# A change to a kernel

A Trainium2 kernel in raw Bass. Each change is traced through the code before it is run; then its result is given, and at the end why.

## The inputs

From the reference program:

~~~python
kernel_name = 'mk_lm_tower_d1_tok_ids256_r4_e03eda'
~~~

The reference program's inputs, by name, type and shape:

~~~text
x: int32 [4, 512]
mask_BSS_b0_1: bool [4, 512, 512]
fside_BSS_rel_dist: float32 [4, 512, 512]
L0_tok_atom_embed: float32 [100, 64]
L0_tok_neighbor_embed: float32 [100, 64]
L0_tok_w_rd: float32 [64]
L0_tok_w1: float32 [128, 64]
L0_tok_b1: float32 [64]
L0_tok_gamma: float32 [64]
L0_tok_beta: float32 [64]
L0_tok_w2: float32 [64, 64]
L0_tok_b2: float32 [64]
L0_attn_pos_phases: float32 [4096, 32]
L0_attn_window_deltas: float32 [5]
L0_attn_mc_w: float32 [64, 64]
L0_attn_mc_b: float32 [64]
L0_attn_hop_w1: float32 [96, 64]
L0_attn_hop_b1: float32 [64]
L0_attn_hop_w2: float32 [64, 132]
L0_attn_hop_b2: float32 [132]
L0_attn_cpe_w: float32 [64, 32]
L0_attn_cpe_b: float32 [32]
L0_attn_ve_w: float32 [64, 64]
L0_attn_ve_b: float32 [64]
L0_attn_kce_w: float32 [64, 64]
L0_attn_kce_b: float32 [64]
L0_attn_ksk_w1: float32 [128, 64]
L0_attn_ksk_b1: float32 [64]
L0_attn_ksk_w2: float32 [64, 32]
L0_attn_ksk_b2: float32 [32]
L0_attn_sg_w1: float32 [64, 32]
L0_attn_sg_b1: float32 [32]
L0_attn_sg_w2: float32 [32, 1]
L0_attn_sg_b2: float32 [1]
L0_attn_ln_g: float32 [64]
L0_attn_ln_b: float32 [64]
L0_attn_out_w: float32 [64, 64]
L0_attn_out_b: float32 [64]
L0_ffn_Wg: float32 [64, 8]
L0_ffn_bg: float32 [8]
L0_ffn_W1: float32 [8, 64, 128]
L0_ffn_b1: float32 [8, 128]
L0_ffn_W2: float32 [8, 128, 64]
L0_ffn_b2: float32 [8, 64]
~~~

## The kernel

This version passes the check below. Parts that the changes do not touch are left out, as marked.

~~~python
from contextlib import ExitStack
import numpy as np
import concourse.bass as bass
from concourse import mybir
F32 = mybir.dt.float32
F32R = mybir.dt.float32r
BF16 = mybir.dt.bfloat16
U8 = mybir.dt.uint8
I8 = mybir.dt.int8
I32 = mybir.dt.int32
ALU = mybir.AluOpType
ACT = mybir.ActivationFunctionType
AX_X = mybir.AxisListType.X
P = 128
B, L, D = 4, 512, 64
NG, NH_ = 2, 2
NC = L // P
ATOMS = 100
PH, H, W = 32, 4, 5
E, HID = 8, 128
SGH = 32
EPS = 1e-5
BIG = 2.0 ** 100
PI = float(np.float32(np.pi))
TWO_PI = 6.283185
C1 = 6.28125
C2 = float(2 * np.pi - 6.28125)
ROUND = 1.5 * 2.0 ** 23
# ... lines 29 to 34 stand in the diff
FOLD = [("pp_tok", P, NC * PH), ("deltas", P, W), ("kce_T_bd", P, P), ("ksk1c_bd", P, P), ("ksk1c_dup", D, P),
        ("kce_b", D, 1), ("ksk_b1", P, 1), ("vk_bd", P, VK), ("vk_b", P, VK), ("ln_g", P, 1), ("out_bd", P, P),
# ... lines 37 to 43 stand in the diff
ORDER = ("T0 T0 T0 T1 T0 T1 T0 T1 T0 T0 T1 W0 T1 P0 T1 P0 T1 P0 Q0 P0 P0 Q0 P1 Q0 Q0 P1 Q0 Q0 Q0 Q0 P1 C0 "
         "P1 P1 C0 Q1 C0 Q1 C0 C0 Q1 C0 Q1 Q1 Q1 Q1 Q1 C0 C0 C0 C1 C1 C1 C1 C1 X0 C1 X0 C1 C1 C1 X0 X1 X0 "
         "X0 X1 X0 X0 X0 X0 X0 X0 X0 X0 X0 X0 X1 X0 X0 X1 X0 X0 X0 X0 X1 X1 X1 X0 X0 X0 X1 X1 X1 X1 X1 X1 "
         "X1 X1 X1 X1 X1 X1 X1 X1 X1 X1 X1").split()
def follow(stages):
    running = {}
    for name in ORDER:
        if name not in running:
            running[name] = stages[name[0]](int(name[1]))
        next(running[name])
def offsets(table):
    at, out = 0, {}
    for name, rows, cols in table:
        out[name] = (rows, at, at + cols)
        at += cols
    return out, at
def tower(nc, ids, dist, mask, early, folded, late, ffn, mrows, out):
# ... lines 61 to 64 left out
    with ExitStack() as ctx:
        def sb(name, shape, dt=F32):
            return ctx.enter_context(nc.sbuf_tensor(name, shape, dt))
        def sem(name):
            return ctx.enter_context(nc.semaphore(name))
        bank = [ctx.enter_context(nc.psum_tensor(f"bank{i}", [P, 512], F32)) for i in range(8)]
        early_sb = sb("early_sb", [P, early_n])
        late_sb = sb("late_sb", [P, late_n])
        ffn_sb = sb("ffn_sb", [P, ffn_n])
        fold_sb = sb("fold_sb", [P, fold_n])
# ... lines 75 to 82 stand in the diff
        tables = sb("tables", [ATOMS, 2 * D])
        half_pi = sb("half_pi", [P, 1])
        wk_bd = sb("wk_bd", [P, P])
        ksk_bias = sb("ksk_bias", [P, 1])
        outw_g = sb("outw_g", [P, P])
        row_bias = sb("row_bias", [P, D])
        NA = NC * PH + W
# ... lines 90 to 94 left out
        half_turn = sb("half_turn", [P, NC, PH])
# ... lines 96 to 100 left out
        onehot = sb("onehot", [ATOMS, B * L])
        neigh = sb("neigh", [P, B, NC, D])
        dist_sb = sb("dist_sb", [P, B, NC, L])
        mask_in = sb("mask_in", [P, B, NC, L // 4], I32)
        mask_sb = mask_in[:, :, :, :].bitcast(U8)
        sq = sb("sq", [P, 8, D + 1])
        sq_c = sb("sq_c", [P, L])
        h = sb("h", [P, NG, NC, NH_, D])
        hc = sb("hc", [P, NC, NH_, D])
        x = sb("x", [P, NG, NC, NH_, D])
# ... lines 111 to 119 left out
        proj = sb("proj", [P, 5, L])
        x_t, cx, hop_g, ksk_g, sg_g = [proj[0:n, i] for i, n in enumerate((P, P, P, P, 2 * SGH))]
        vk = sb("vk", [P, NG, NC, VK])
        vk_flat = vk[:, 1].rearrange("p c k -> p (c k)")
        f_t, hn = vk_flat[:, 0:L], vk_flat[:, L:2 * L].rearrange("p (c f d) -> p c f d", f=NH_, d=D)
        kph = sb("kph", [P, NG, 2, 8, PH])
        kph_abs = sb("kph_abs", [P, 2, 8, PH])
        zg = sb("zg", [P, NG, 40])
        tg = sb("tg", [P, NG, 40])
        gate = sb("gate", [P, NG, 8])
        gsum = sb("gsum", [P, NG, 8])
# ... lines 131 to 135 left out
        gcr = sb("gcr", [P, NG, 8])
        phi = sb("phi", [P, 32])
        mag = sb("mag", [P, 32])
        thn = sb("thn", [P, 8, H * PH])
        thn_flat = thn[:, :, :].rearrange("p t q -> p (t q)")
        h1_t = thn_flat[:, L:2 * L]
        q_sc = sb("q_sc", [P, 2, 8, H * PH])
        ids_sb = q_sc[0:B, 0, 0:4, :].rearrange("p t l -> p (t l)").bitcast(I32)
        ids_bf = thn_flat[0:B, 0:L // 2].bitcast(BF16)
        pick_bf = thn_flat[0:B, L // 2:L // 2 + B * ATOMS // 2].bitcast(BF16)
        feat = sb("feat", [P, NG, 2, 8, P])
# ... lines 147 to 153 left out
        t_c = dist_flat[:, 5120:7168].rearrange("p (g t q) -> p g t q", g=NG, t=8)
        th = dist_flat[:, 7168:8192].rearrange("p (t q) -> p t q", t=8)
        h3 = sb("h3", [P, NG, NC, NH_, D])
        xhl = sb("xhl", [P, 8, 2 * D + D // 2], F32R)
        x2 = hc
        xp1 = [sb(f"xp1_{g}", [P, 8 * P], F32R) for g in range(NG)]
        xp2 = [sb(f"xp2_{g}", [D + MASK_ROWS, 8 * P], F32R) for g in range(NG)]
# ... lines 161 to 166 left out
        mrow_lo = mask_flat[0:D + MASK_ROWS, 1024:2048]
        hid = sb("hid", [P, HB, 512])
        y_t = proj[:, 3:5]
        early_in, ids_in, fold_in, late_in, ffn_in = [sem(n + "_in") for n in ("early", "ids", "fold", "late", "ffn")]
# ... lines 171 to 181 stand in the diff
            x2_centred x2_sq xhl_set xp1_mm xp1_set score_mm score_read mask_set xp2_mm xp2_set w1_hi w1_lo
            hid_mm hid_set b2_hi b2_lo y_mm y_copied yt_mm y_set""".split()
        S = {n: sem(n) for n in names}
        hid_bank = (0, 1, 3)
# ... lines 186 to 189 left out
        def bc(t, n):
            return t.unsqueeze(2).broadcast_to([P, t.shape[1], n])
        def bc_rows(t, n):
            return t.unsqueeze(2).broadcast_to([t.shape[0], t.shape[1], n])
        def rows_bc(t, n):
            return t.unsqueeze(1).broadcast_to([P, n, t.shape[1]])
        def b3(i):
            return bank[i][:, :].rearrange("p (t d) -> p t d", d=D)
        def pair(t, c):
            return t[:, c, :, :].rearrange("p f d -> p (f d)")
        def flat(t):
            return t.rearrange("p a b -> p (a b)")
# ... lines 202 to 204 left out
        def _(sp):
# ... lines 206 to 215 left out
            sp.dma_start(late_sb[:, :], late).then_inc(late_in, 16)
# ... lines 217 to 219 left out
            for g in range(NG):
                for k in range(2):
                    sp.wait_ge(S["y_set"], 2 * g + k + 1)
                    for f in range(NH_):
                        sp.dma_start(out[2 * g + f, 2 * k * P:(2 * k + 2) * P].rearrange("(c p) d -> p c d", p=P),
                                     h[:, g, 2 * k:2 * k + 2, f]).then_inc(stored, 16)
# ... lines 226 to 238 stand in the diff
                    pool.wait_ge(dist_in[b], 32)
                    for c in range(NC):
                        diag = mask_sb[:, b, c, c * P:(c + 1) * P].bitcast(I8)
                        nc.gpsimd.affine_select(out=diag, in_=diag, compare_op=ALU.not_equal, fill=0.0, base=0,
                                                pattern=[[-1, P]], channel_multiplier=1).then_inc(S["diag_off"], 1)
# ... lines 244 to 248 left out
                if g == 0:
                    pool.wait_ge(S["trig_set"], 2)
                    for n in range(NG):
                        for f in range(NH_):
                            for k, trig in ((0, ang_cos), (1, ang_sin)):
                                dst = feat[:, n, 1, :, k * PH:(k + 1) * PH].rearrange("p (c f) q -> p c f q", f=2)[:, :, f]
                                nc.gpsimd.tensor_copy(dst, trig[:, 0:NC * PH].rearrange("p (c q) -> p c q", q=PH)
                                                      ).then_inc(S["kang_set"], 1)
                yield
            def project(g):
# ... lines 259 to 265 stand in the diff
                                        ALU.add).then_inc(S["hx_set"], 1)
                yield
                yield
                pool.wait_ge(S["vk_set"], NC * (g + 1))
                pool.wait_ge(S["gate_set"], g + 1)
                gate2 = gate[:, g].rearrange("p (c f) -> p c f", f=2).unsqueeze(3).broadcast_to([P, NC, NH_, D])
# ... lines 272 to 274 left out
            def queries(g):
                yield
                pool.wait_ge(S["center_tanh"], 2 * g + 2)
# ... lines 278 to 280 left out
                nc.gpsimd.tensor_tensor(th[:].rearrange("p (c f) (h q) -> p c (f h) q", f=2, q=PH),
                                        t_c[:, g].rearrange("p (c f) (h q) -> p c (f h) q", f=2, q=PH),
                                        half_turn[:].unsqueeze(2).broadcast_to([P, NC, 2 * H, PH]),
# ... lines 284 to 292 left out
                t3 = th[:, 4:8].rearrange("p t (h q) -> p (t h) q", q=PH)
                pool.wait_ge(S["th_base"], g + 1)
                nc.gpsimd.tensor_tensor(t3, t3, bc(phi[:, 16:32], PH), ALU.add).then_inc(S["th_shifted"], 1)
                yield
                yield
                for k in range(2):
                    pool.wait_ge(S["cos_set"], 2 * g + k + 1)
                    q3 = q_sc[:, 0, 4 * k:4 * k + 4].rearrange("p t (h q) -> p (t h) q", q=PH)
                    pool.wait_ge(S["mag_set"], g + 1)
                    nc.gpsimd.tensor_tensor(q3, q3, bc(mag[:, 16 * k:16 * k + 16], PH), ALU.mult).then_inc(S["q_cos"], 1)
# ... lines 303 to 306 left out
            def weights(g):
                pool.wait_ge(ffn_in, 32)
                mr = slice(D, D + MASK_ROWS)
                pool.wait_ge(S["kang_set"], 8)
                pool.wait_ge(S["b2_hi"], 1)
                nc.gpsimd.tensor_tensor(eb2[mr, D:2 * D], K["e_b2"][mr, :], eb2[mr, 0:D].bitcast(F32),
                                        ALU.subtract).then_inc(S["b2_lo"], 1)
                pool.wait_ge(S["w1_hi"], 2)
                pool.wait_ge(S["b2_lo"], 1)
                nc.gpsimd.tensor_tensor(w1lo[0:D, :], K["e_w1"][0:D, :], w1hi[:].bitcast(F32)[0:D, :],
                                        ALU.subtract).then_inc(S["w1_lo"], 1)
# ... lines 318 to 327 left out
        def _(act):
            def token(g):
                act.wait_ge(S["neigh_mm"], g + 1)
                nc.scalar.copy(neigh[:, 2 * g:2 * g + 2].rearrange("p b c d -> p (b c) d"),
                               b3(5 if g == 0 else 7)).then_inc(S["neigh_set"], 1)
# ... lines 333 to 337 left out
                nc.scalar.copy(h1_t[:, :], bank[4][:, :]).then_inc(S["h1_copied"], 1)
# ... lines 339 to 348 left out
                                     scale=K["gamma"]).then_inc(S["f_set"], 1)
                yield
                act.wait_ge(S["x_centred"], g + 1)
# ... lines 352 to 358 stand in the diff
                                         scale=-1.0).then_inc(S["trig_set"], 1)
                yield
            def project(g):
                act.wait_ge(late_in, 16)
                act.wait_ge(S["xt_mm"], g + 1)
                if g:
                    act.wait_ge(S["vk_mm"], NC * g)
# ... lines 366 to 371 stand in the diff
                nc.scalar.activation(hop_g[:, :], bank[1][:, :], ACT.Gelu, bias=K["hop_b1"]).then_inc(S["hop_set"], 1)
                act.wait_ge(S["sg_mm"], g + 1)
                nc.scalar.activation(sg_g[:, :], bank[2][0:2 * SGH, :], ACT.Gelu,
                                     bias=K["sg_b1"]).then_inc(S["sg_set"], 1)
                yield
                act.wait_ge(S["ksk_mm"], g + 1)
                act.wait_ge(S["fold_set"], 1)
                if g:
                    act.wait_ge(S["st_mm"], g)
                nc.scalar.activation(ksk_g[:, :], bank[2][:, :], ACT.Gelu,
                                     bias=ksk_bias[:, :]).then_inc(S["ksk_set"], 1)
                act.wait_ge(S["zg_set"], g + 1)
                nc.scalar.activation(tg[:, g], zg[:, g], ACT.Tanh, scale=0.5).then_inc(S["tg_set"], 1)
                yield
                act.wait_ge(S["vk_set"], NC * (g + 1))
# ... lines 387 to 398 stand in the diff
                nc.scalar.activation(wexp[:], wexp[:], ACT.Exp).then_inc(S["w_exp"], 1)
                yield
                yield
                act.wait_ge(S["kph_abs_set"], g + 1)
                for k in range(2):
                    for n, src, bias, scale in ((3, kph[:, g, k], None, TWO_PI / 2), (2, kph_abs[:, k], half_pi, -TWO_PI / 2)):
                        ins = nc.scalar.activation(feat[:, g, k, :, n * PH:(n + 1) * PH], src, ACT.Sin, scale=scale,
# ... lines 406 to 423 left out
            def chunks(g):
                for k in range(2):
# ... lines 426 to 428 left out
                    nc.scalar.copy(k_t[:, 2 * k:2 * k + 2].rearrange("p c f i -> p (c f i)"),
                                   bank[4 + k][:, :]).then_inc(S["ktr_set"], 1)
                yield
                for k in range(2):
                    act.wait_ge(S["qtr_mm"], 2 * g + k + 1)
                    nc.scalar.copy(q_t[:, 2 * k:2 * k + 2].rearrange("p c f i -> p (c f i)"),
# ... lines 435 to 444 left out
                nc.scalar.activation(sq_c[:, :], bank[7][:, :], ACT.Square, scale=D ** -0.5).then_inc(S["comb_sq"], 1)
                nc.scalar.copy(cc_t[:, :], bank[7][:, :]).then_inc(S["cct_set"], 1)
                yield
# ... lines 448 to 453 stand in the diff
                nc.scalar.copy(w1lo[D:D + MASK_ROWS, :], mrow_in[D:D + MASK_ROWS, :]).then_inc(S["w1_hi"], 1)
                yield
            def experts(g):
# ... lines 457 to 460 left out
                for k in range(2):
                    act.wait_ge(S["xp1_mm"], 2 * g + k + 1)
                    nc.scalar.copy(xp1[g][:, 512 * k:512 * k + 512], bank[x_bank[g] + k][:, :]).then_inc(S["xp1_set"], 1)
                yield
                for k in range(2):
                    act.wait_ge(S["xp2_mm"], 2 * g + k + 1)
                    nc.scalar.copy(xp2[g][:, 512 * k:512 * k + 512], bank[x_bank[g] + k][0:D + MASK_ROWS, :]).then_inc(S["xp2_set"], 1)
                yield
                def copy_y(k):
# ... lines 470 to 472 left out
                    nc.scalar.copy(y_t[:, k], bank[2][:, :]).then_inc(S["y_copied"], 1)
# ... lines 474 to 487 left out
        def _(pe):
# ... lines 489 to 495 left out
            def token(g):
                if g == 0:
                    pe.wait_ge(S["ids_set"], 2)
                    for n in range(B):
                        nc.tensor.matmul(bank[n][0:ATOMS, :], pick_bf[:, n * ATOMS:(n + 1) * ATOMS], ids_bf[:, :],
                                         start=True, stop=True).then_inc(S["spread_mm"], 1)
                    pe.wait_ge(S["w1_centred"], 2)
                    nc.tensor.matmul(bank[6][0:ATOMS, 0:D], K["atom_T1"], w1ac[:, :], start=True, stop=True)
                    nc.tensor.matmul(bank[6][0:ATOMS, D:2 * D], K["neigh_T"], w1bc[:, :], start=True,
                                     stop=True).then_inc(S["tables_mm"], 1)
                    pe.wait_ge(S["tables_set"], 1)
                    pe.wait_ge(S["onehot_set"], 4)
# ... lines 508 to 511 left out
                mm.then_inc(S["neigh_mm"], 1)
                yield
                pe.wait_ge(S["neigh_set"], g + 1)
                if g:
                    pe.wait_ge(S["h1_copied"], g)
                def rows(f):
                    return bank[4][f * D:(f + 1) * D, :]
                for f in range(NH_):
                    b = 2 * g + f
                    nc.tensor.matmul(rows(f), tables[:, 0:D], onehot[:, b * L:(b + 1) * L], start=True, stop=False,
                                     skip_group_check=True)
                yield
                for j in range(NC):
                    for f in range(NH_):
# ... lines 526 to 528 left out
                        mm = nc.tensor.matmul(rows(f), neigh[:, b, j], dist_sb[:, b, j], start=False,
                                              stop=(j == NC - 1), skip_group_check=True)
# ... lines 531 to 542 left out
                pe.wait_ge(S["f_set"], g) if g else pe.wait_ge(S["neigh_set"], 2)
                for c in range(NC):
                    mm = nc.tensor.transpose(bank[7][:, c * P:(c + 1) * P], pair(hn, c), ident)
# ... lines 546 to 556 left out
            def project(g):
                pe.wait_ge(late_in, 16)
                pe.wait_ge(S["x_set"], g + 1)
                if g:
                    pe.wait_ge(S["gate_read"], g)
                for c in range(NC):
# ... lines 563 to 583 stand in the diff
                    nc.tensor.matmul(bank[1][:, c * 8:(c + 1) * 8], hop_g[:, c * P:(c + 1) * P], K["hop2w_bd"],
                                     start=True, stop=True)
                pe.wait_ge(S["sg_set"], g + 1)
                for c in range(NC):
                    mm = nc.tensor.matmul(bank[1][:, 32 + c * 2:34 + c * 2], sg_g[:, c * P:(c + 1) * P], K["sg2_bd"],
# ... lines 589 to 617 stand in the diff
                    mm = nc.tensor.matmul(bank[0][:, 2 * n:8], ones[:, 0:P], gate[:, g, 0:8 - 2 * n], start=False,
                                          stop=True, skip_group_check=True)
                mm.then_inc(S["gate_mm"], 1)
                yield
# ... lines 622 to 624 left out
            def chunks(g):
                pe.wait_ge(S["k_feat"], 2 * g + 2)
                pe.wait_ge(S["kang_set"], 8)
                if g == 0:
                    pe.wait_ge(S["h_set"], NG)
                pe.wait_ge(S["h3_set"], g) if g else pe.wait_ge(S["h1_copied"], NG)
# ... lines 631 to 643 left out
                else:
                    pe.wait_ge(S["h1_norm"], NG)
                    pe.wait_ge(S["f_set"], NG)
# ... lines 647 to 651 left out
                def scores(c):
# ... lines 653 to 657 left out
                    lo, hi = slice(0, D), slice(D, P)
# ... lines 659 to 676 left out
                def outputs(c):
# ... lines 678 to 682 left out
                    for f in range(NH_):
                        nc.tensor.matmul(out_rows(c, f), vk[:, g, c, f * D:(f + 1) * D], s_m[:, c % 2, 0, f],
                                         start=True, stop=False, skip_group_check=True)
                    for f in range(NH_):
                        mm = nc.tensor.matmul(out_rows(c, f), values(g)[:, c, f], s_m[:, c % 2, 1, f],
                                              start=False, stop=(c == 0), skip_group_check=True)
                    if c:
                        for f in range(NH_):
                            mm = nc.tensor.matmul(out_rows(c, f), state[:, c - 1, f * D:(f + 1) * D], q_t[:, c, f],
                                                  start=False, stop=True, skip_group_check=True)
# ... lines 693 to 717 left out
            def experts(g):
                yield
                yield
                pe.wait_ge(S["xhl_set"], g + 1)
# ... lines 722 to 728 stand in the diff
                        mm = nc.tensor.transpose(bank[i + n][:, t * P:(t + 1) * P], f32[:, 4 * n + t, 0:2 * D], ident)
# ... lines 730 to 736 stand in the diff
                mm.then_inc(S["score_mm"], 1)
                yield
                pe.wait_ge(S["mask_set"], g + 1)
                for n in range(2):
# ... lines 741 to 750 left out
                def hidden(n):
# ... lines 752 to 755 left out
                    toks = slice(k * 512, (k + 1) * 512)
# ... lines 757 to 792 left out
        def _(dve):
            steps = [0]
            def link(ins):
                steps[0] += 1
                ins.then_inc(dve_step, 1)
                dve.wait_ge(dve_step, steps[0])
# ... lines 799 to 811 left out
            def variance(squares):
                link(nc.vector.tensor_reduce(rs_v[:, 0:8], squares[:, :, :], AX_X, ALU.add))
            def centre(dst, src, done):
                link(nc.vector.tensor_reduce(st_sum[:, :], src, AX_X, ALU.add))
# ... lines 816 to 821 stand in the diff
                nc.vector.tensor_copy(pick_bf.rearrange("k (b a) -> k b a", b=B), bc_rows(K["ident"][0:B, 0:B], ATOMS)).then_inc(S["ids_set"], 1)
                nc.vector.tensor_reduce(w_mean[:, 0:1], K["w1a_b1"], AX_X, ALU.add)
                link(nc.vector.tensor_reduce(w_mean[0:D, 1:2], K["w1b"], AX_X, ALU.add))
                link(nc.vector.tensor_scalar(w_mean[:, 0:1], w_mean[:, 0:1], -1.0 / D, None, ALU.mult))
                link(nc.vector.tensor_scalar(w_mean[0:D, 1:2], w_mean[0:D, 1:2], -1.0 / D, None, ALU.mult))
                nc.vector.tensor_scalar(w1ac[:, :], K["w1a_b1"], w_mean[:, 0:1], None, ALU.add).then_inc(S["w1_centred"], 1)
                nc.vector.tensor_scalar(w1bc[:, :], K["w1b"], w_mean[0:D, 1:2], K["w_rd"], ALU.add,
                                        ALU.mult).then_inc(S["w1_centred"], 1)
                for n in range(4):
                    dve.wait_ge(S["spread_mm"], n + 1)
                    nc.vector.tensor_scalar(onehot[:, n * 512:(n + 1) * 512], bank[n][0:ATOMS, :],
                                            K["part_id"][0:ATOMS, :], None, ALU.is_equal).then_inc(S["onehot_set"], 1)
                dve.wait_ge(S["tables_mm"], 1)
                nc.vector.tensor_copy(tables[:, :], bank[6][0:ATOMS, 0:2 * D]).then_inc(S["tables_set"], 1)
            def mask_batch(b):
                dve.wait_ge(dist_in[b], 32)
                dve.wait_ge(S["diag_off"], NC * (b + 1))
                for k in range(2):
                    rows = slice(2 * k, 2 * k + 2)
                    nc.vector.tensor_tensor(dist_sb[:, b, rows], dist_sb[:, b, rows], mask_sb[:, b, rows],
# ... lines 842 to 848 stand in the diff
                link(nc.vector.tensor_scalar(ang[:, n2:], K["deltas"], 0.1, None, ALU.mult))
                link(nc.vector.tensor_scalar(ang_n[:, :], ang[:, :], 1.0 / (2 * np.pi), ROUND, ALU.mult, ALU.add))
                link(nc.vector.tensor_scalar(ang_n[:, :], ang_n[:, :], ROUND, None, ALU.subtract))
                link(nc.vector.scalar_tensor_tensor(out=ang[:, :], in0=ang_n[:, :], scalar=-C1, in1=ang[:, :],
# ... lines 853 to 857 left out
                nc.vector.tensor_scalar(half_turn[:].rearrange("p c q -> p (c q)"), ang[:, 0:n2], 1.0 / np.pi, None, ALU.mult)
# ... lines 859 to 872 left out
            def token(g):
# ... lines 874 to 891 left out
                nc.vector.tensor_tensor(v8(h[:, g]), b3(5), rows_bc(K["b2_rows"], 8), ALU.add).then_inc(S["h_set"], 1)
# ... lines 893 to 895 left out
                dve.wait_ge(S["x_sq"], g + 1)
                variance(sq)
                rsqrt(st_r[:, :], 8)
# ... lines 899 to 934 stand in the diff
            def queries(g):
                link(nc.vector.tensor_scalar(wden[:, :], tg[:, g, 0:32], 1.1, None, ALU.add))
                link(nc.vector.tensor_tensor(wden[:, :], wden[:, :], wden[:, :], ALU.mult))
                link(nc.vector.tensor_scalar(wden[:, :], wden[:, :], 1e-6, None, ALU.add))
                link(nc.vector.reciprocal(wden[:, :], wden[:, :]))
                nc.vector.tensor_tensor(wexp[:], wden[:, :].unsqueeze(2).broadcast_to([P, 32, W]),
                                        rows_bc(d_exp[:, :], 32), ALU.mult).then_inc(S["w_pre"], 1)
                yield
                dve.wait_ge(S["kq_tanh"], g + 1)
                dve.wait_ge(S["st_tanh"], g + 1)
                if g:
                    dve.wait_ge(S["k_feat"], 2 * g)
                magnitude(kph_abs[:], kph[:, g]).then_inc(S["kph_abs_set"], 1)
# ... lines 948 to 950 left out
                link(nc.vector.tensor_tensor(wtmp[:], wexp[:], rows_bc(ang_cos[:, NC * PH:], 32), ALU.mult))
                nc.vector.tensor_reduce(csum[:, 0], wtmp[:], AX_X, ALU.add)
                link(nc.vector.tensor_tensor(wexp[:], wexp[:], rows_bc(ang_sin[:, NC * PH:], 32), ALU.mult))
# ... lines 954 to 957 left out
                link(nc.vector.tensor_scalar(rs_q[:, 32:40], gsum[:, g], 1.0, float(PH), ALU.max, ALU.mult))
# ... lines 959 to 965 left out
                link(nc.vector.reciprocal(wscr[:, 1], wscr[:, 1]))
                nc.vector.tensor_tensor(wscr[:, 2], csum[:, 1], wscr[:, 1], ALU.mult).then_inc(S["at_arg"], 1)
                link(nc.vector.tensor_scalar(wden[:, :], wden[:, :], 1e-6, float(H * np.sqrt(PH)), ALU.add, ALU.mult))
                link(nc.vector.reciprocal(wden[:, :], wden[:, :]))
# ... lines 970 to 975 left out
                link(nc.vector.tensor_scalar(wscr[:, 1], wscr[:, 3], -4.0 / np.pi, 1.0, ALU.mult, ALU.add))
# ... lines 977 to 979 left out
                nc.vector.scalar_tensor_tensor(out=phi[:, :], in0=wscr[:, 3], scalar=2.0 / np.pi,
# ... lines 981 to 983 left out
                for k in range(2):
                    tiles = slice(4 * k, 4 * k + 4)
                    t3 = th[:, tiles].rearrange("p t (h q) -> p (t h) q", q=PH)
                    if k == 0:
                        link(nc.vector.tensor_tensor(t3, t3, bc(phi[:, 0:16], PH), ALU.add))
# ... lines 989 to 992 left out
                    link(nc.vector.tensor_scalar(thn[:, tiles], th[:, tiles], 2 * ROUND, 2 * ROUND, ALU.add, ALU.subtract))
                    nc.vector.tensor_tensor(th[:, tiles], th[:, tiles], thn[:, tiles], ALU.subtract).then_inc(S["th_set"], 1)
# ... lines 995 to 998 left out
                for k in range(2):
                    dve.wait_ge(S["sin_set"], 2 * g + k + 1)
                    q3 = q_sc[:, 1, 4 * k:4 * k + 4].rearrange("p t (h q) -> p (t h) q", q=PH)
                    nc.vector.tensor_tensor(q3, q3, bc(mag[:, 16 * k:16 * k + 16], PH), ALU.mult).then_inc(S["q_sin"], 1)
                yield
                for k in range(2):
                    tiles = slice(4 * k, 4 * k + 4)
                    dve.wait_ge(S["q_sin"], 2 * g + k + 1)
                    dve.wait_ge(S["q_cos"], 2 * g + k + 1)
                    for n in (1, 0):
                        ins = nc.vector.tensor_tensor(q_sc[:, n, tiles, 0:2 * PH], q_sc[:, n, tiles, 0:2 * PH],
                                                      q_sc[:, n, tiles, 2 * PH:4 * PH], ALU.add)
                    link(ins)
                    for n in range(2):
                        ins = nc.vector.tensor_tensor(feat[:, g, 0, tiles, n * PH:(n + 1) * PH], q_sc[:, n, tiles, 0:PH],
                                                      q_sc[:, n, tiles, PH:2 * PH], ALU.add)
                    ins.then_inc(S["q_sum"], 1)
                yield
            def chunks(g):
                tri2 = K["tri"].unsqueeze(1).broadcast_to([P, 2, P])
# ... lines 1019 to 1049 left out
                yield
                dve.wait_ge(S["attn_mm"], g + 1)
                link(nc.vector.tensor_tensor(v8(comb[:]), b3(5), bc(st_c[:, :], D), ALU.mult))
                dve.wait_ge(S["hx_set"], g + 1)
# ... lines 1054 to 1059 stand in the diff
                link(nc.vector.tensor_tensor(mrow_lo[mr, :], mrow_in[mr, :], w1lo[mr, :].bitcast(F32), ALU.subtract))
                link(nc.vector.tensor_scalar(mrow_lo[mr, :], mrow_lo[mr, :], K["sel_lo"][mr, :], None, ALU.mult))
                nc.vector.scalar_tensor_tensor(out=w1lo[mr, :], in0=w1lo[mr, :].bitcast(F32), scalar=K["sel_hi"][mr, :],
                                               in1=mrow_lo[mr, :], op0=ALU.mult, op1=ALU.add).then_inc(S["w1_lo"], 1)
                yield
            def experts(g):
# ... lines 1066 to 1075 left out
                nc.vector.tensor_tensor(xhl[:, :, 0:D], v8(x2[:]), xhl[:, :, D:2 * D].bitcast(F32),
                                        ALU.subtract).then_inc(S["xhl_set"], 1)
                yield
                dve.wait_ge(S["score_mm"], g + 1)
                nc.vector.tensor_tensor(score[:], bank[x_bank[g] + 3][:, 0:64].rearrange("p (t e) -> p t e", e=E),
                                        rows_bc(K["bg"], 8), ALU.add).then_inc(S["score_read"], 1)
                dve.wait_ge(S["score_read"], g + 1)
                chosen = [sel, sel2]
                for k in range(2):
                    link(nc.vector.tensor_reduce(best[:, :], score[:], AX_X, ALU.max))
                    link(nc.vector.tensor_tensor(chosen[k][:], score[:], bc(best[:, :], E), ALU.is_equal))
                    link(nc.vector.tensor_tensor(chosen[k][:], chosen[k][:], rows_bc(K["tie"], 8), ALU.mult))
                    link(nc.vector.tensor_reduce(best[:, :], chosen[k][:], AX_X, ALU.max))
                    link(nc.vector.tensor_tensor(chosen[k][:], rows_bc(K["tie"], 8), bc(best[:, :], E), ALU.is_equal))
# ... lines 1090 to 1097 left out
                def output(k):
                    dve.wait_ge(S["yt_mm"], 2 * g + k + 1)
                    yt = bank[6 + k][:, :].rearrange("p (c j d) -> p j c d", j=2, d=D)
                    tiles = slice(4 * k, 4 * k + 4)
# ... lines 1102 to 1111 left out
def kernel(x, mask_BSS_b0_1, fside_BSS_rel_dist, L0_tok_atom_embed, L0_tok_neighbor_embed, L0_tok_w_rd, L0_tok_w1,
# ... lines 1113 to 1115 left out
           L0_attn_ksk_w2, L0_attn_ksk_b2, L0_attn_sg_w1, L0_attn_sg_b1, L0_attn_sg_w2, L0_attn_sg_b2, L0_attn_ln_g,
# ... lines 1117 to 1119 left out
    f = np.float32
    arr = lambda t: np.asarray(t)
    row = lambda t: np.tile(arr(t)[None, :], (P, 1))
    col = lambda t, n=1: np.tile(arr(t).reshape(-1), n)[:, None]
    def bd(w):
        w = arr(w)
        o = np.zeros((2 * w.shape[0], 2 * w.shape[1]), f)
        o[:w.shape[0], :w.shape[1]] = w
        o[w.shape[0]:, w.shape[1]:] = w
        return o
    def pack(table, parts):
        at, n = offsets(table)
        o = np.zeros((P, n), f)
        for name, (rows, a, b) in at.items():
            o[:rows, a:b] = parts[name]
        return o
    w1, ksk1, hop1 = arr(L0_tok_w1), arr(L0_attn_ksk_w1), arr(L0_attn_hop_w1)
    hop2 = arr(L0_attn_hop_w2).reshape(D, H, PH + 1)
    hopb2 = arr(L0_attn_hop_b2).reshape(H, PH + 1)
    pp = arr(L0_attn_pos_phases)[:L]
    twice = lambda w: np.concatenate([arr(w), arr(w)], axis=1)
    early = pack(EARLY, {
        "atom_T1": np.concatenate([arr(L0_tok_atom_embed).T, np.ones((1, ATOMS), f)]),
        "neigh_T": arr(L0_tok_neighbor_embed).T,
        "w1a_b1": np.concatenate([w1[:D], arr(L0_tok_b1)[None, :]]), "w1b": w1[D:], "w_rd": col(L0_tok_w_rd),
        "part_id": np.arange(P, dtype=f)[:, None], "gamma": col(L0_tok_gamma, 2), "beta": col(L0_tok_beta, 2),
# ... lines 1146 to 1151 stand in the diff
        "hop_b1": col(L0_attn_hop_b1, 2), "ksk1x_bd": bd(ksk1[:D]), "kce_T_bd": bd(arr(L0_attn_kce_w).T),
        "ksk1c_bd": bd(ksk1[D:]), "ksk1c_dup": twice(ksk1[D:]), "kce_b": col(L0_attn_kce_b),
        "ksk_b1": col(L0_attn_ksk_b1, 2),
        "vk_bd": np.concatenate([bd(L0_attn_mc_w), bd(L0_attn_ve_w), bd(L0_attn_cpe_w)], axis=1),
# ... lines 1156 to 1163 stand in the diff
    folded, late = pack(FOLD, parts), pack(LATE, parts)
    e_w1 = arr(L0_ffn_W1).transpose(1, 0, 2).reshape(D, E * HID)
    e_b2 = np.zeros((P, D), f)
    e_b2[D + E:D + 2 * E] = arr(L0_ffn_b2)
    which = np.arange(P)[:, None]
    ffn = pack(FFN, {
        "wg": np.tile(arr(L0_ffn_Wg), (2, 1)), "bg": row(L0_ffn_bg), "e_w1": np.tile(e_w1, (2, 1)),
        "e_w2": arr(L0_ffn_W2).transpose(1, 0, 2).reshape(HID, E * D), "e_b2": e_b2,
        "tie": np.tile(np.arange(E, 0, -1, dtype=f)[None, :], (P, 1)),
        "sel_hi": (which != D + 2 * E + 1).astype(f), "sel_lo": (which == D + 2 * E + 1).astype(f)})
    mrows = np.zeros((MASK_ROWS, E, HID), f)
    mrows[np.arange(E), np.arange(E)] = -BIG
    mrows[2 * E:2 * E + 2] = arr(L0_ffn_b1)
    dist_t = np.ascontiguousarray(arr(fside_BSS_rel_dist).transpose(0, 2, 1))
    mask_t = np.ascontiguousarray(arr(mask_BSS_b0_1).transpose(0, 2, 1)).view(np.int32)
    arrays = {"ids": arr(x).reshape(B, L), "dist": dist_t, "mask": mask_t,
              "early": early, "folded": folded, "late": late, "ffn": ffn, "mrows": mrows.reshape(MASK_ROWS, E * HID)}
# ... lines 1181 to 1183 left out
    out = nc.dram_tensor("out", (B, L, D), F32, kind="ExternalOutput").ap()
# ... lines 1185 to 1187 left out
~~~

## The check

Each version is built for the chip and then run in the instruction-level simulator with its race detector on. The run must end, and the outputs must be finite and agree with the reference within bounds. A version can fail by a data race, a semaphore race, a deadlock, NaN or inf, wrong values, a read of memory that it has not written, or a refusal by the build. The simulator fills memory that was never written with NaN and refuses most reads of bytes that still belong to an earlier tile. The race detector takes semaphore waits and drains, with what follows from them, as order. Queue order serves between TensorE's matmuls and transposes, except in the row-tile case below; on another engine it does not order a compute instruction's write after an earlier compute instruction's read, whatever the distance. It also counts as data races, when nothing orders them, two engines on one PSUM bank and 32-partition quadrant, reads included; two matmuls from different row tiles of one tiling mode into one bank and quadrant; and two Pool instructions in which different Q7 cores both read or both write the same 16 partitions, the cores being counted from each operand's start partition. A wait on an engine's compute instruction covers its earlier compute instructions. Most reads of SBUF or PSUM bytes last written under another tensor's name are refused, padding included.

## Change 1, to the kernel above

~~~diff
--- before.py
+++ after.py
@@ -29,6 +29,7 @@
 MASK_ROWS = 32
 HB = 4
 VK = 2 * (2 * D + PH)
+ROWS = 33
 EARLY = [("atom_T1", D + 1, ATOMS), ("neigh_T", D, ATOMS), ("w1a_b1", D + 1, D), ("w1b", D, D),
          ("w_rd", D, 1), ("part_id", P, 1), ("gamma", P, 1), ("beta", P, 1), ("w2_bd", P, P),
          ("b2_rows", P, D), ("ident", P, P), ("tri", P, P), ("half_ones", P, NH_)]
@@ -37,7 +38,7 @@
         ("ln_b", D, P), ("out_w", D, D), ("out_b", P, D)]
 LATE = [("pp_T", PH, L), ("hop1x_bd", P, P), ("hop1p", PH, P), ("hop_b1", P, 1), ("ksk1x_bd", P, P),
         ("sg1_bd", P, 2 * SGH), ("sg_b1", 2 * SGH, 1), ("sg2_bd", 2 * SGH, 2), ("sg_b2", P, 1),
-        ("ksk2_bd", P, 2 * PH), ("ksk_b2", P, PH), ("hop2c_bd", P, 2 * P), ("hop_b2c", P, P),
+        ("ksk2_bd", P, 2 * PH), ("hop2c_bd", P, 2 * P), ("phase_rows", ROWS, P + PH),
         ("hop2w_bd", P, 2 * H), ("hop_b2w", P, H)]
 FFN = [("wg", P, E), ("bg", P, E), ("e_w1", P, E * HID), ("e_w2", P, E * D), ("e_b2", P, D),
        ("tie", P, E), ("sel_hi", P, 1), ("sel_lo", P, 1)]
@@ -75,8 +76,11 @@
         def view(tile, table):
             return {k: tile[0:r, a:b] for k, (r, a, b) in table.items()}
         K = view(early_sb, early_at) | view(late_sb, late_at) | view(ffn_sb, ffn_at) | view(fold_sb, fold_at)
-        ones = sb("ones", [P, 512])
+        ones = sb("ones", [P, P])
         invpos = sb("invpos", [P, L])
+        run_mean = sb("run_mean", [P, NC, P])
+        ones_r = sb("ones_r", [ROWS, P], F32R)
+        bias_r = sb("bias_r", [ROWS, P + PH], F32R)
         w_mean = sb("w_mean", [D + 1, 2])
         w1ac = sb("w1ac", [D + 1, D])
         w1bc = sb("w1bc", [D, D])
@@ -171,11 +175,11 @@
         dist_in = [sem(f"dist_in{b}") for b in range(B)]
         stored = sem("stored")
         dve_step, pool_step = sem("dve_step"), sem("pool_step")
-        names = """ones_set w1_centred tables_mm tables_set ids_set spread_mm onehot_set neigh_mm neigh_set diag_off
+        names = """ones_set pos_set inv_set run_set rows_hi rows_lo w1_centred tables_mm tables_set ids_set spread_mm onehot_set neigh_mm neigh_set diag_off
             dist_masked h1_mm h1_copied h1t_mm h1_sq h1_norm hn_mm f_set h2_mm h_set x_centred x_sq x_set
             trig_abs trig_set kang_set fold_mm fold_set fused_set
-            xt_mm xt_set cx_set hop_mm hop_set sg_mm sg_set vk_mm vk_set z_mm zg_set tg_set ksk_mm ksk_set
-            center_mm center_set center_tanh st_mm st_set kq_tanh st_tanh gate_set gate_mm gate_read
+            xt_mm xt_set cx_mm cx_set hop_mm hop_set sg_mm sg_set vk_mm vk_set z_mm zg_set tg_set ksk_mm ksk_set
+            center_mm center_tanh st_mm kq_tanh st_tanh gate_set gate_mm gate_read
             w_pre w_exp at_arg at_set kph_abs_set k_feat th_set tha_set sin_set cos_set q_sum phi_set mag_set th_shifted q_cos q_sin
             ktr_mm ktr_set qtr_mm qtr_set s_mm s_masked state_mm state_set out_mm comb_sq var_mm var_read values_set th_base gcr_set stored_q
             cct_set attn_mm h3_set hx_set
@@ -226,13 +230,17 @@
             sp.wait_ge(stored, 2 * 16 * B)
         @block.gpsimd
         def _(pool):
+            nc.gpsimd.iota(invpos[:, :], [[1, L]], base=1, channel_multiplier=0,
+                           allow_small_or_imprecise_dtypes=True).then_inc(S["pos_set"], 1)
             nc.gpsimd.memset(ones[:, :], 1.0).then_inc(S["ones_set"], 1)
             nc.gpsimd.memset(half_pi[:, :], PI / 2).then_inc(S["ones_set"], 1)
             nc.gpsimd.memset(sq[:, :, D:D + 1], EPS).then_inc(S["ones_set"], 1)
-            nc.gpsimd.iota(invpos[:, :], [[1, L]], base=1, channel_multiplier=0,
-                           allow_small_or_imprecise_dtypes=True).then_inc(S["ones_set"], 1)
             nc.gpsimd.memset(xhl[:, :, 2 * D + 16:2 * D + 18].bitcast(F32), 1.0).then_inc(S["ones_set"], 1)
             nc.gpsimd.memset(xhl[:, :, 2 * D + 18:].bitcast(F32), 0.0).then_inc(S["ones_set"], 1)
+            pool.wait_ge(S["inv_set"], 1)
+            nc.gpsimd.affine_select(out=run_mean[:], in_=invpos[:, :].rearrange("p (c t) -> p c t", t=P), compare_op=ALU.is_ge,
+                                    fill=0.0, base=0, pattern=[[0, NC], [1, P]],
+                                    channel_multiplier=-1).then_inc(S["run_set"], 1)
             def token(g):
                 for f in range(NH_):
                     b = 2 * g + f
@@ -259,7 +267,7 @@
                 yield
                 pool.wait_ge(S["fused_set"], 1)
                 pool.wait_ge(S["x_set"], g + 1)
-                pool.wait_ge(S["xt_mm"], g + 1)
+                pool.wait_ge(S["cx_mm"], g + 1)
                 nc.gpsimd.tensor_tensor(v8(x[:, g]), v8(h[:, g]), v8(x[:, g]), ALU.add).then_inc(pool_step, 1)
                 pool.wait_ge(pool_step, g + 1)
                 nc.gpsimd.tensor_tensor(v8(x[:, g]), v8(x[:, g]), rows_bc(row_bias[:, :], 8),
@@ -352,7 +360,7 @@
                 nc.scalar.activation(sq[:, :, 0:D], v8(hc[:]), ACT.Square, scale=D ** -0.5).then_inc(S["x_sq"], 1)
                 yield
                 if g == 0:
-                    act.wait_ge(S["ones_set"], 6)
+                    act.wait_ge(S["ones_set"], 5)
                     act.wait_ge(S["trig_abs"], 1)
                     nc.scalar.activation(ang_sin[:, :], ang[:, :], ACT.Sin).then_inc(S["trig_set"], 1)
                     nc.scalar.activation(ang_cos[:, :], ang_abs[:, :], ACT.Sin, bias=half_pi[:, :],
@@ -366,6 +374,8 @@
                     act.wait_ge(S["ksk_mm"], g)
                 nc.scalar.copy(x_t[:, :], bank[0][:, :]).then_inc(S["xt_set"], 1)
                 yield
+                act.wait_ge(S["cx_mm"], g + 1)
+                nc.scalar.copy(cx[:, :], bank[3][:, :]).then_inc(S["cx_set"], 1)
                 act.wait_ge(S["hop_mm"], g + 1)
                 if g:
                     act.wait_ge(S["center_mm"], 2 * g)
@@ -387,12 +397,12 @@
                 nc.scalar.activation(kph[:, g, 0].rearrange("p (c f) q -> p c (f q)", f=2), vk[:, g, :, 4 * D:VK],
                                      ACT.Tanh).then_inc(S["kq_tanh"], 1)
                 for k in range(2):
-                    act.wait_ge(S["center_set"], 2 * g + k + 1)
-                    half = flat(t_c[:, g, 4 * k:4 * k + 4])
-                    nc.scalar.activation(half, half, ACT.Tanh).then_inc(S["center_tanh"], 1)
-                yield
-                act.wait_ge(S["st_set"], g + 1)
-                nc.scalar.activation(kph[:, g, 1], kph[:, g, 1], ACT.Tanh).then_inc(S["st_tanh"], 1)
+                    act.wait_ge(S["center_mm"], 2 * g + k + 1)
+                    nc.scalar.activation(flat(t_c[:, g, 4 * k:4 * k + 4]), bank[2 + k][:, :],
+                                         ACT.Tanh).then_inc(S["center_tanh"], 1)
+                yield
+                act.wait_ge(S["st_mm"], g + 1)
+                nc.scalar.activation(flat(kph[:, g, 1]), bank[1][:, 0:256], ACT.Tanh).then_inc(S["st_tanh"], 1)
                 yield
             def queries(g):
                 act.wait_ge(S["w_pre"], g + 1)
@@ -448,6 +458,9 @@
                 yield
                 yield
             def weights(g):
+                act.wait_ge(late_in, 16)
+                nc.scalar.copy(ones_r[:, :], ones[0:ROWS, :]).then_inc(S["rows_hi"], 1)
+                nc.scalar.copy(bias_r[:, :], K["phase_rows"]).then_inc(S["rows_hi"], 1)
                 act.wait_ge(ffn_in, 32)
                 nc.scalar.copy(eb2[D:D + MASK_ROWS, 0:D], K["e_b2"][D:D + MASK_ROWS, :]).then_inc(S["b2_hi"], 1)
                 nc.scalar.copy(w1hi[:, :], K["e_w1"]).then_inc(S["w1_hi"], 1)
@@ -563,21 +576,34 @@
                     mm = nc.tensor.transpose(bank[0][:, c * P:(c + 1) * P], pair(x[:, g], c), ident)
                 mm.then_inc(S["xt_mm"], 1)
                 yield
+                def running(c):
+                    mm = nc.tensor.matmul(bank[3][:, c * P:(c + 1) * P], pair(x[:, g], c), run_mean[:, c, :],
+                                          start=(c == 0), stop=(c == NC - 1), skip_group_check=True)
+                    if c < NC - 1:
+                        mm = nc.tensor.matmul(bank[3][:, (c + 1) * P:L], pair(x[:, g], c), invpos[:, (c + 1) * P:L],
+                                              start=(c == 0), stop=False, skip_group_check=True)
+                    return mm
+                pe.wait_ge(S["run_set"], 1)
+                if g:
+                    pe.wait_ge(S["center_tanh"], 2 * g)
+                running(0)
                 pe.wait_ge(S["xt_set"], g + 1)
                 if g:
-                    pe.wait_ge(S["st_set"], g)
+                    pe.wait_ge(S["st_tanh"], g)
                 nc.tensor.matmul(bank[1][:, :], K["hop1x_bd"], x_t[:, :], start=True, stop=False)
                 nc.tensor.matmul(bank[1][:, :], K["hop1p"], K["pp_T"], start=False, stop=True).then_inc(S["hop_mm"], 1)
-                if g:
-                    pe.wait_ge(S["center_set"], 2 * g)
                 nc.tensor.matmul(bank[2][0:2 * SGH, :], K["sg1_bd"], x_t[:, :], start=True,
                                  stop=True).then_inc(S["sg_mm"], 1)
+                for c in range(1, NC):
+                    mm = running(c)
+                mm.then_inc(S["cx_mm"], 1)
                 pe.wait_ge(S["fold_set"], 1)
                 def joint(c, i):
                     nc.tensor.matmul(bank[i][:, 0:VK], x_t[:, c * P:(c + 1) * P], K["vk_bd"], start=True,
                                      stop=True).then_inc(S["vk_mm"], 1)
-                joint(0, 3)
-                joint(1, 0)
+                joint(0, 0)
+                pe.wait_ge(S["cx_set"], g + 1)
+                joint(1, 3)
                 yield
                 pe.wait_ge(S["hop_set"], g + 1)
                 for c in range(NC):
@@ -589,29 +615,33 @@
                                           start=True, stop=True)
                 mm.then_inc(S["z_mm"], 1)
                 nc.tensor.matmul(bank[2][:, :], K["ksk1x_bd"], x_t[:, :], start=True, stop=False)
-                pe.wait_ge(S["cx_set"], g + 1)
                 nc.tensor.matmul(bank[2][:, :], wk_bd[:, :], cx[:, :], start=False, stop=True).then_inc(S["ksk_mm"], 1)
-                for c, i in ((2, 3), (3, 0)):
+                for c, i in ((2, 0), (3, 3)):
                     pe.wait_ge(S["vk_set"], NC * g + c - 1)
                     joint(c, i)
                 yield
                 def center(k, i):
+                    rows = bias_r[:, 0:P].unsqueeze(1).broadcast_to([ROWS, 2, P])
                     for c in (0, 1):
-                        mm = nc.tensor.matmul(bank[i][:, c * 256:(c + 1) * 256],
-                                              hop_g[:, (2 * k + c) * P:(2 * k + c + 1) * P], K["hop2c_bd"],
-                                              start=True, stop=True)
+                        half = bank[i][:, c * 256:(c + 1) * 256]
+                        nc.tensor.matmul(half, ones_r[:, :], rows, start=True, stop=False)
+                        mm = nc.tensor.matmul(half, hop_g[:, (2 * k + c) * P:(2 * k + c + 1) * P], K["hop2c_bd"],
+                                              start=False, stop=True)
                     mm.then_inc(S["center_mm"], 1)
+                pe.wait_ge(S["rows_hi"], 2)
+                pe.wait_ge(S["rows_lo"], 1)
                 pe.wait_ge(S["ksk_set"], g + 1)
                 center(0, 2)
-                pe.wait_ge(S["vk_set"], NC * g + 3)
+                pe.wait_ge(S["vk_set"], NC * g + 4)
                 center(1, 3)
                 yield
                 pe.wait_ge(S["zg_set"], g + 1)
+                rows = bias_r[:, P:P + PH].unsqueeze(1).broadcast_to([ROWS, 2, PH])
                 for c in range(NC):
-                    mm = nc.tensor.matmul(bank[1][:, c * 64:(c + 1) * 64], ksk_g[:, c * P:(c + 1) * P], K["ksk2_bd"],
-                                          start=True, stop=True)
+                    part = bank[1][:, c * 64:(c + 1) * 64]
+                    nc.tensor.matmul(part, ones_r[:, :], rows, start=True, stop=False)
+                    mm = nc.tensor.matmul(part, ksk_g[:, c * P:(c + 1) * P], K["ksk2_bd"], start=False, stop=True)
                 mm.then_inc(S["st_mm"], 1)
-                pe.wait_ge(S["vk_set"], NC * g + 4)
                 pe.wait_ge(S["gate_set"], g + 1)
                 nc.tensor.matmul(bank[0][:, 0:8], K["tri"], gate[:, g], start=True, stop=True)
                 for n in range(1, NC):
@@ -722,7 +752,7 @@
                 i = x_bank[g]
                 if g == 0:
                     pe.wait_ge(S["gate_read"], NG)
-                    pe.wait_ge(S["st_set"], NG)
+                    pe.wait_ge(S["st_tanh"], NG)
                 f32 = xhl[:].bitcast(F32)
                 for n in range(2):
                     for t in range(4):
@@ -730,7 +760,7 @@
                     mm.then_inc(S["xp1_mm"], 1)
                 pe.wait_ge(S["xp1_set"], 2 * g + 2)
                 if g == 0:
-                    pe.wait_ge(S["center_set"], 2 * NG)
+                    pe.wait_ge(S["center_tanh"], 2 * NG)
                 for t in range(8):
                     mm = nc.tensor.matmul(bank[i + 3][:, t * E:(t + 1) * E], xp1[g][:, t * P:(t + 1) * P].bitcast(F32), K["wg"],
                                           start=True, stop=True)
@@ -816,6 +846,8 @@
                 nc.vector.scalar_tensor_tensor(out=dst, in0=bc(st_sum[:, :], D), scalar=-1.0 / D, in1=src,
                                                op0=ALU.mult, op1=ALU.add).then_inc(S[done], 1)
             def tok_tables():
+                dve.wait_ge(S["pos_set"], 1)
+                nc.vector.reciprocal(invpos[:, :], invpos[:, :]).then_inc(S["inv_set"], 1)
                 dve.wait_ge(ids_in, 16)
                 nc.vector.tensor_copy(ids_bf[:, :], ids_sb).then_inc(S["ids_set"], 1)
                 dve.wait_ge(early_in, 16)
@@ -842,7 +874,6 @@
                                             ALU.mult).then_inc(S["dist_masked"], 1)
             def constants():
                 dve.wait_ge(S["ones_set"], 5)
-                link(nc.vector.reciprocal(invpos[:, :], invpos[:, :]))
                 dve.wait_ge(fold_in, 16)
                 n2 = NC * PH
                 nc.vector.tensor_copy(ang[:, 0:n2], K["pp_tok"])
@@ -899,36 +930,24 @@
                 nc.vector.tensor_tensor(v8(x[:, g]), v8(hc[:]), bc(st_r[:, :], D), ALU.mult).then_inc(S["x_set"], 1)
                 yield
             def project(g):
-                dve.wait_ge(late_in, 16)
-                dve.wait_ge(S["xt_set"], g + 1)
-                if g:
-                    dve.wait_ge(S["ksk_mm"], g)
-                link(nc.vector.tensor_tensor_scan(cx[:, :], ones[:, :], x_t[:, :], 0.0, ALU.mult, ALU.add))
-                nc.vector.tensor_tensor(cx[:, :], cx[:, :], invpos[:, :], ALU.mult).then_inc(S["cx_set"], 1)
                 yield
                 def joint(c, i):
                     dve.wait_ge(S["vk_mm"], NC * g + c + 1)
                     nc.vector.tensor_tensor(vk[:, g, c], bank[i][:, 0:VK], K["vk_b"], ALU.add).then_inc(S["vk_set"], 1)
-                joint(0, 3)
-                joint(1, 0)
-                yield
+                joint(0, 0)
+                joint(1, 3)
+                yield
+                dve.wait_ge(late_in, 16)
                 dve.wait_ge(S["z_mm"], g + 1)
                 nc.vector.tensor_tensor(zg[:, g, 0:32].rearrange("p (t h) -> p t h", h=H),
                                         bank[1][:, 0:32].rearrange("p (t h) -> p t h", h=H), rows_bc(K["hop_b2w"], 8), ALU.add)
                 nc.vector.tensor_scalar(zg[:, g, 32:40], bank[1][:, 32:40], K["sg_b2"], None, ALU.add).then_inc(S["zg_set"], 1)
-                joint(2, 3)
-                joint(3, 0)
+                joint(2, 0)
+                joint(3, 3)
                 dve.wait_ge(S["tg_set"], g + 1)
                 nc.vector.tensor_scalar(gate[:, g], tg[:, g, 32:40], 0.5, 0.5, ALU.mult, ALU.add).then_inc(S["gate_set"], 1)
                 yield
-                for k, i in ((0, 2), (1, 3)):
-                    dve.wait_ge(S["center_mm"], 2 * g + k + 1)
-                    nc.vector.tensor_tensor(t_c[:, g, 4 * k:4 * k + 4], bank[i][:, :].rearrange("p (t q) -> p t q", q=P),
-                                            rows_bc(K["hop_b2c"], 4), ALU.add).then_inc(S["center_set"], 1)
-                yield
-                dve.wait_ge(S["st_mm"], g + 1)
-                nc.vector.tensor_tensor(kph[:, g, 1], bank[1][:, 0:256].rearrange("p (t q) -> p t q", q=PH),
-                                        rows_bc(K["ksk_b2"], 8), ALU.add).then_inc(S["st_set"], 1)
+                yield
                 dve.wait_ge(S["gate_mm"], g + 1)
                 nc.vector.tensor_copy(gsum[:, g], bank[0][:, 0:8]).then_inc(S["gate_read"], 1)
                 yield
@@ -1054,6 +1073,10 @@
                 nc.vector.tensor_tensor(v8(h3[:, g]), v8(comb[:]), v8(x[:, g]), ALU.add).then_inc(S["h3_set"], 1)
                 yield
             def weights(g):
+                low = slice(ROWS - 1, ROWS)
+                dve.wait_ge(S["rows_hi"], 2)
+                nc.vector.tensor_tensor(bias_r[low, :], K["phase_rows"][low, :], bias_r[low, :].bitcast(F32),
+                                        ALU.subtract).then_inc(S["rows_lo"], 1)
                 dve.wait_ge(ffn_in, 32)
                 dve.wait_ge(S["w1_hi"], 2)
                 mr = slice(D, D + MASK_ROWS)
@@ -1146,6 +1169,8 @@
         "w2_bd": bd(L0_tok_w2), "b2_rows": row(L0_tok_b2), "ident": np.eye(P, dtype=f),
         "tri": np.triu(np.ones((P, P), f)),
         "half_ones": (np.arange(P)[:, None] // D == np.arange(NH_)[None, :]).astype(f)})
+    phase_rows = np.zeros((ROWS, P + PH), f)
+    phase_rows[[0, ROWS - 1]] = np.concatenate([hopb2[:, :PH].reshape(P), arr(L0_attn_ksk_b2)])
     parts = {
         "pp_T": pp.T, "pp_tok": pp.reshape(NC, P, PH).transpose(1, 0, 2).reshape(P, NC * PH),
         "deltas": row(L0_attn_window_deltas), "hop1x_bd": bd(hop1[:D]), "hop1p": twice(hop1[D:]),
@@ -1156,8 +1181,8 @@
         "vk_b": row(np.concatenate([arr(t) for t in (L0_attn_mc_b, L0_attn_mc_b, L0_attn_ve_b, L0_attn_ve_b,
                                                      L0_attn_cpe_b, L0_attn_cpe_b)])),
         "sg1_bd": bd(L0_attn_sg_w1), "sg_b1": col(L0_attn_sg_b1, 2), "sg2_bd": bd(L0_attn_sg_w2),
-        "sg_b2": col(L0_attn_sg_b2, P), "ksk2_bd": bd(L0_attn_ksk_w2), "ksk_b2": row(L0_attn_ksk_b2),
-        "hop2c_bd": bd(hop2[:, :, :PH].reshape(D, P)), "hop_b2c": row(hopb2[:, :PH].reshape(P)),
+        "sg_b2": col(L0_attn_sg_b2, P), "ksk2_bd": bd(L0_attn_ksk_w2),
+        "hop2c_bd": bd(hop2[:, :, :PH].reshape(D, P)), "phase_rows": phase_rows,
         "hop2w_bd": bd(hop2[:, :, PH]), "hop_b2w": row(hopb2[:, PH]),
         "ln_g": col(L0_attn_ln_g, 2), "out_bd": bd(L0_attn_out_w), "ln_b": np.tile(col(L0_attn_ln_b), (1, P)),
         "out_w": arr(L0_attn_out_w), "out_b": row(L0_attn_out_b)}
~~~

### Trace

1. Hunks, in order.
   - Constants: `ROWS = 33`.
   - LATE: drops `ksk_b2` and `hop_b2c`, adds `phase_rows` [33, 160].
   - SBUF: `ones` becomes [P,128]; `run_mean`, `ones_r`, `bias_r` are new.
   - Semaphores: adds pos/inv/run/rows_hi/rows_lo/cx_mm; drops center_set and st_set.
   - Pool: iota first on `pos_set`, five `ones_set` memsets, then `affine_select` into `run_mean`. `project` waits `cx_mm`.
   - ACT: ones_set wait 6→5, `cx` copy from bank 3, Tanh straight from banks 2/3 and bank 1, two F32R copies in `weights`.
   - PE: `running(c)` in bank 3, joints on banks 0/3 with order swapped, bias matmuls in `center` and st, waits renamed in `experts`.
   - DVE: reciprocal moves to `tok_tables`; scan, center add and st add go; low row added in `weights`.
   - Host: `phase_rows` rows 0 and 32.

2. Does the start-up chain close? Pool iota → `pos_set` 1 → DVE reciprocal in place → `inv_set` 1 → Pool `affine_select` → `run_set` 1. Pool blocks at `inv_set` only after the five memsets are issued, so DVE `constants` (wait 5) cannot be starved by it. The reciprocal follows only `pos_set`. If `mask_batch` were called before `tok_tables`, `diag_off` would be stuck. The call order is in left-out lines; `tok_tables` feeds the first PE stage. No cycle shows in print.

3. Do the `ones_set` counts agree? The increments are ones, half_pi, sq, xhl, xhl = 5. ACT waits 5, DVE waits 5. No unchanged printed wait asks for 6.

4. Is `run_mean` right? The pattern value is t − p, kept where ≥ 0, so `run_mean[p,c,t]` = 1/(128c+t+1) for p ≤ t, else 0. The existing diagonal call has the same polarity: true keeps, false fills. With `pair(x,c)` [128 tokens, 128 features] stationary, out[feature,t] sums p ≤ t. The later columns use `invpos[:, (c+1)*P:L]`, equal on all partitions because `channel_multiplier=0`. That is the running mean the scan gave.

5. Could two start flags in bank 3 spoil it? c=0: columns 0:128 start, then 128:512 start. The Trainium skill's PSUM page says `first_mm` clears the bits of the whole 2 KiB bank but not the data. Columns 0:128 get no later matmul, so their data stands. Columns 128:512 have bits set by the second. c=1 adds to 128:256 and 256:512, c=2 to 256:384 and 384:512, c=3 to 384:512 with stop. Every accumulation meets a set bit. All carry `skip_group_check=True`. Other matmuls between them go to banks 1 and 2.

6. Bank 3 over time, g=0: the onehot reads are closed by PE's `onehot_set` 4 wait. `running(0)` now comes ahead of `fold_set`, where the old first use of bank 3 came after it. Was the fold in bank 3? The fold matmuls are in left-out lines; nothing printed puts them there, so this stays open without a printed conflict. Then ACT reads bank 3 after `cx_mm`, joint(1,3) waits `cx_set`, joint(3,3) waits `vk_set` 2, and center(1,3) waits `vk_set` 4. g=1: `running(0)` waits `center_tanh` 2, which is both ACT reads.

7. Bank 0: transposes, ACT copy, PE waits `xt_set` before hop, so joint(0,0) is safe. joint(2,0) waits `vk_set` 4g+1. The gate matmul lost its `vk_set` 4g+4 wait, but `center(1,3)` earlier in the PE queue now takes that same value. g=1 transposes keep `gate_read`.

8. Banks 1 and 2: z follows `hop_set`, st follows `zg_set`, and g=1 hop waits `st_tanh` 1, the ACT read. ksk follows `sg_set`, center(0,2) follows `ksk_set`, and g=1 sg comes after the `center_tanh` 2 wait at `running(0)`. The experts' waits on the tanh names cover the same reads.

9. Bias rows: do `ones_r` and `bias_r` have all bytes written? ACT copies all 33 rows, rows 1..31 zero from `pack`. Did ACT see `ones`? W0 comes after seven T0 steps, and the `ones_set` 5 wait lies in token's last segment, so it is earlier on ACT. DVE at partition 32 waits `rows_hi` 2 and writes full − rounded; both inputs start in quadrant 1. PE waits `rows_hi` 2 and `rows_lo` 1. Rows 0 and 32 then sum to hi + lo, against ones: finite and accurate. `late_in` for DVE follows through `rows_hi`.

10. Are these matmuls legal? Both operands F32R, K=33 from partition 0, moving [33,2,128] = 256 or [33,2,32] = 64, matching the output counts. Bias start/stop False, then data stop True, closes each group before the next start. Is K=33 against K=128 a row-tile clash? They are different tiling modes, both at row 0; hop1p (K=32) after hop1x_bd already does this in bank 1. A 2D output with a 3D moving view agrees in element count; the Trainium skill does not say how the builder compares shapes.

11. WAR on the moved writers. `cx` on ACT for g=1: the x_t segment waits `ksk_mm` g, covering the g=0 reader. `x` on Pool: `cx_mm` covers transposes and running sums. `t_c` overlays `dist_sb` (5120:7168): T1's distance matmuls end before P0's fourth segment in ORDER, so `center_mm` covers those PE reads. DVE's earlier writes there are ordered through `dist_masked`. `kph[:, g, 1]` is read by DVE after `st_tanh`. Layouts: t = 2c+f fills both the 256- and 64-column blocks as before.

12. Removed DVE waits: `xt_set`, `ksk_mm`, `center_mm`, `st_mm` go with their readers. `late_in` moves ahead of `hop_b2w`; `vk_b` is in FOLD, not LATE. Segments stay five on DVE, ACT and PE, matching five P0 in ORDER.

13. Deadlock in P seg 2: PE running → `cx_mm` → ACT cx → `cx_set` → PE joint(1,3). ACT needs nothing later from PE for this. PE's `rows_lo` comes from W0, before any P. g=1 waits name P0 segments 4 and 5, earlier in ORDER. No cycle.

14. Space: −1536 + 2048 + 512 + 640 = +1664 B per partition, LATE unchanged (−160 +160 columns). The total cannot be formed from the print. Semaphores grow by four net.

15. Weighing: no printed line leads to a fault. The riskiest access is `running(0)` into bank 3, closed for g=1 by `center_tanh` 2 and for g=0 by `onehot_set` 4 apart from the unseen fold bank. Next are the mixed F32R/F32 groups in `center`. The forecast is a pass.

Verdict before the run: it passes the check (chance of passing: 72 in 100).

### Result

The version passed the check. It also gave the right result on a Trainium2 chip.

## Why change 1 passed

A near version failed with a data race:

~~~text
RaceCondition: Single-core race (core 0)
READ(x) without proper synchronization with prior op WRITE(x) which is Pool instruction #39, but this READ is only synchronized with Pool instructions through #28.
Prior Instruction I-129 :  PL TensorTensor wait:S[xt_mm]>=1 out=[dt.float32@x_set:[[1024, 128], [1, 512]]] in=[dt.float32@h_set:[[1024, 128], [1, 512]], dt.float32@x_set:[[1024, 128], [1, 512]]] op=AluOpType.add  update:S[pool_step]++1
[cut]
~~~

From that version to this one (the hunks that bear on the fault; 2 others are left out):

~~~diff
--- before.py
+++ after.py
@@ -268,5 +268,5 @@
                 pool.wait_ge(S["fused_set"], 1)
                 pool.wait_ge(S["x_set"], g + 1)
-                pool.wait_ge(S["xt_mm"], g + 1)
+                pool.wait_ge(S["cx_mm"], g + 1)
                 nc.gpsimd.tensor_tensor(v8(x[:, g]), v8(h[:, g]), v8(x[:, g]), ALU.add).then_inc(pool_step, 1)
                 pool.wait_ge(pool_step, g + 1)
~~~

The change gives the PE a second, later read of `x`. `running(c)` uses `pair(x[:, g], c)` as an operand, while Pool overwrites `x[:, g]` in place with `h` plus `x`. Before the change the printed PE readers in `project` were the transposes that end in `xt_mm`, so that wait was enough.

Here Pool waits `pool.wait_ge(S["cx_mm"], g + 1)`. The increment sits on the last matmul of `running(3)`, after the transposes and all other `running` matmuls on the PE queue, so it covers every such read.

The near version kept the `xt_mm` wait. Its message names Pool instruction #39, I-129, a TensorTensor add with `wait:S[xt_mm]>=1` that writes `x` and increments `pool_step`: the first add, for g = 0. The conflicting READ(x) is ordered with Pool only through #28. The reader is cut off; of the printed readers of `x` outside Pool, only the `running` matmuls are neither covered by `xt_mm` nor behind `hx_set`, and they could take `h` plus `x` in place of `x`.

The deciding rule comes from the message and the code: the read must be ordered with that write, and a wait on the transposes does not cover later matmuls. The two other hunks are not printed; the one shown changes exactly the wait of I-129.

The trace in hindsight. The forecast was right. Step 11 decided it: "`cx_mm` covers transposes and running sums" is the line whose older form raced, though step 15 ranked bank 3 as riskier.

Step 13 is false in "g=1 waits name P0 segments 4 and 5": ACT's `act.wait_ge(S["ksk_mm"], g)` names a matmul of PE segment 3. That is earlier still, so no cycle follows.

Recounted and right: five `ones_set` increments, +1664 B, four more semaphores, seven T0 before W0, 256 and 64 columns.

Open doubts that the pass settles for this build and simulator: the call order in step 2, the fold's bank in step 6, the operand shapes in step 10. The first two, the `dist_sb` overlay in step 11 and the space total in step 14 rested on left-out lines.

To carry over. When a change gives an engine a new, later read of a buffer that another engine overwrites in place, check that the overwriter's wait names an increment at or after the last new read, not the one that sufficed for the old readers.
